# A change to a kernel

A Trainium2 kernel in raw Bass. Each change is traced through the code before it is run; then its result is given, and at the end why.

## The inputs

The reference program's inputs, by name, type and shape:

~~~text
L0_attn_x: float32 [2, 2048, 128]
L0_attn_W_in: float32 [642, 128]
L0_attn_conv_w: float32 [384, 1, 4]
L0_attn_conv_b: float32 [384]
L0_attn_A_log: float32 [2]
L0_attn_dt_bias: float32 [2]
L0_attn_D_skip: float32 [2]
L0_attn_W_out: float32 [128, 256]
L0_ffn_w_gate: float32 [128, 8]
L0_ffn_w_noise: float32 [128, 8]
L0_ffn_Wd: float32 [8, 128, 64]
L0_ffn_bd: float32 [8, 64]
L0_ffn_Wu: float32 [8, 64, 128]
L0_ffn_bu: float32 [8, 128]
L1_attn_W_q: float32 [128, 128]
L1_ffn_router_w: float32 [8, 128]
L1_ffn_w1: float32 [8, 512, 128]
L1_ffn_b1: float32 [8, 512]
L1_ffn_w2: float32 [8, 128, 512]
L1_ffn_b2: float32 [8, 128]
~~~

## The kernel

This version passes the check below. Parts that the changes do not touch are left out, as marked.

~~~python
from contextlib import ExitStack
import concourse.bass as bass
from concourse import mybir
F32 = mybir.dt.float32
F32R = mybir.dt.float32r
ALU = mybir.AluOpType
ACT = mybir.ActivationFunctionType
AX = mybir.AxisListType
P = 128
TILE = 512
CH = TILE // P
NT = 8
NB = 2
NCHUNK = NT * CH
H = 2
N = 64
TAPS = 4
HIST = TAPS - 1
NE = 8
M0 = 4
FT = 4
EPS = 1e-5
# ... lines 23 to 25 left out
class Steps:
    def __init__(self, sem, per):
        self.sem, self.per = sem, per
    def begin(self, t, k=0):
        self.base, self.k = t * self.per, k
    def inc(self, ins):
        ins.then_inc(self.sem, 1)
        self.k += 1
    def wait(self, eng, back=0):
        eng.wait_ge(self.sem, self.base + self.k - back)
    def then(self, eng, op, *args, **named):
        if self.k:
            self.wait(eng)
        self.inc(op(*args, **named))
    def end(self):
        assert self.k == self.per, (self.sem, self.k, self.per)
def weave(*parts):
    parts = list(parts)
    while parts:
        for p in list(parts):
            if next(p, parts) is parts:
                parts.remove(p)
# ... lines 48 to 63 stand in the diff
        do(i, i % 2)
    with fori(2, NT // 2) as j:
        do(2 * j, 0)
        do(2 * j + 1, 1)
    for i in range(NT, NT + 3):
        do(i, i % 2)
# ... lines 70 to 81 stand in the diff
def build_kernel(nc, x, xT, W_inT, conv_w, conv_b, A_log, dt_bias, D_skip, W_outT, w_gate, WdT, bd,
                 Wu, bu, Wq, router_wT, w1T, b1, w2T, b2, const, sel, out):
    ctx = ExitStack()
    with ctx:
        def sb(name, shape, dt=F32):
            return ctx.enter_context(nc.sbuf_tensor(name, shape, dt))
        def bank(name):
            return ctx.enter_context(nc.psum_tensor(name, [P, 512], F32))
        def sem(name):
            return ctx.enter_context(nc.semaphore(name))
        x_sb = sb("x_sb", [P, CH, P])
        xT_sb = sb("xT_sb", [P, NT, TILE])
        const_sb = sb("const_sb", [P, C_COLS])
        convw_sb = sb("convw_sb", [P, 3, TAPS])
        convb_sb = sb("convb_sb", [P, 3])
# ... lines 97 to 106 left out
        wraw = sb("wraw", [P, 2, TILE])
# ... lines 108 to 113 left out
        w_hi = sb("w_hi", [P, 2, NE * FT * P], F32R)
        w_lo = sb("w_lo", [P, 2, NE * FT * P], F32R)
        sel_r = sb("sel_r", [2 * NE, M0 * P + NE * P], F32R)
        bu_r = sb("bu_r", [2 * NE, 2, P], F32R)
        b2_r = sb("b2_r", [2 * NE, 2, P], F32R)
        dtv = sb("dtv", [P, NCHUNK, H])
# ... lines 120 to 126 stand in the diff
        raw = sb("raw", [P, 3, HIST + TILE])
        hist = [sb(f"hist{b}", [P, 3, HIST]) for b in range(NB)]
        acc = sb("acc", [P, 3, TILE])
        BC = [sb(f"BC{b}", [P, TILE]) for b in range(NB)]
        xs = [sb(f"xs{b}", [P, H, TILE]) for b in range(NB)]
        z2 = [sb(f"z2{b}", [P, H, TILE]) for b in range(NB)]
        C0 = [sb("C0", [N, TILE])] * NB
        cur = [sb(f"cur{b}", [P, CH, H, 5]) for b in range(NB)]
        dAU = sb("dAU", [P, H, CH, P])
        E = sb("E", [P, H, CH, P])
# ... lines 137 to 143 left out
        yg = z2
        x1 = [sb(f"x1{b}", [P, CH, P]) for b in range(NB)]
        x1T = sb("x1T", [P, TILE])
        x1T_hi, x1T_lo = sb("x1T_hi", [P, TILE], F32R), sb("x1T_lo", [P, TILE], F32R)
# ... lines 148 to 151 left out
        sel1_sb = E[0:2 * NE, :, :, :].rearrange("p h c q -> p (h c q)")
        x2 = sb("x2", [P, CH, P])
        x2T = xT_sb
# ... lines 155 to 160 stand in the diff
                      ("kmax", [P, CH]), ("oh1", [P, CH, NE]), ("oh2", [P, CH, NE]),
                      ("d", [P, CH]), ("e2", [P, CH]), ("g", [P, CH, NE]), ("sum", [P, CH]))]
                 for k in ("ra", "rb")}
        g16 = {k: sb(f"g16{k}", [P, CH, 2 * NE], F32R) for k in ("ra", "rb")}
        gT = sb("gT", [2 * NE, TILE], F32R)
        KI = [sb(f"KI{b}", [P, P]) for b in range(NB)]
# ... lines 167 to 177 left out
        oT = [dAU[:, h, :, :].rearrange("p c q -> p (c q)") for h in range(H)]
        o_sb = x2
        ps = [bank(f"ps{i}") for i in range(8)]
        ps4 = [p[:, :].rearrange("p (c q) -> p c q", c=CH) for p in ps]
        s_in0 = sem("s_in0")
        s_in = sem("s_in")
# ... lines 184 to 190 stand in the diff
        s_xhi, s_xlo = sem("s_xhi"), sem("s_xlo")
# ... lines 192 to 211 stand in the diff
        A_XT, A_H0, A_H1, A_H2, A_H3, A_GT = range(1, 7)
        s_moeD = sem("s_moeD")
        D_LG, D_B0, D_B1, D_B2, D_B3 = range(1, 6)
        s_tail = sem("s_tail")
        s_x2T, s_G = sem("s_x2T"), sem("s_G")
        s_x1hi, s_x1lo = sem("s_x1hi"), sem("s_x1lo")
        s_rt = {"ra": Steps(sem("s_ra"), 19), "rb": Steps(sem("s_rb"), 23)}
        s_rexp = {k: sem(f"s_{k}e") for k in ("ra", "rb")}
# ... lines 220 to 238 left out
        def apart(eng):
            eng.sem_inc(s_apart, 1)
# ... lines 241 to 247 left out
        def _(sp_):
            sp_.dma_start(const_sb[:], const).then_inc(s_in0, 16)
            sp_.dma_start(small_sb[:, 0, :], A_log).then_inc(s_in0, 16)
            sp_.dma_start(small_sb[:, 1, :], dt_bias).then_inc(s_in0, 16)
            sp_.dma_start(small_sb[:, 2, :], D_skip).then_inc(s_in0, 16)
            sp_.dma_start(Win_sb, W_inT).then_inc(s_in0, 16)
            sp_.dma_start(xT_sb[:, 0:4, :], xT[:, 0:4, :]).then_inc(s_in0, 16)
            sp_.dma_start(xT_sb[:, 4:8, :], xT[:, 4:8, :]).then_inc(s_in0, 16)
            for dst, src in ((convw_sb, conv_w), (convb_sb, conv_b), (Wout_sb, W_outT),
# ... lines 257 to 259 left out
                sp_.dma_start(dst[:], src).then_inc(s_in, 16)
            sp_.dma_start(Wd_sb, WdT).then_inc(s_in, 16)
            sp_.dma_start(sel0_sb, sel[:, 0:M0 * P]).then_inc(s_in, 16)
# ... lines 263 to 269 stand in the diff
                if later(t, 1):
                    sp_.wait_ge(s_ssd, 11 * (t - 1) + S_SC)
                    sp_.wait_ge(s_Cs, 2 * t)
                sp_.dma_start(C0[b][:], BC[b][N:2 * N, :]).then_inc(s_C0, 16)
                if later(t, 1):
                    sp_.wait_ge(s_ln["ln1"][0].sem, s_ln["ln1"][0].per * (t - 1) + 1)
                sp_.dma_start(x_sb[:], x[:, bass.ds(CH * t, CH), :]).then_inc(s_x, 16)
            for t in range(NT):
                tile(t, t % NB)
            def store(u):
                sp_.wait_ge(s_ln["ln4"][0].sem, s_ln["ln4"][0].per * (u + 1))
                sp_.dma_start(out[:, bass.ds(CH * u, CH), :], o_sb[:]).then_inc(s_out, 16)
            for u in range(NT):
                store(u)
            sp_.wait_ge(s_out, 16 * NT)
        LN_RES = 1
# ... lines 286 to 291 stand in the diff
                st.inc(nc.vector.bn_stats(bn[:, c, :], src[:, c, :]))
                yield
            for c in range(CH):
                st.wait(dve, back=CH - 1)
                apart(dve)
                ins = nc.vector.bn_aggr(mv[:, c, :], bn[:, c, :])
                if c == CH - 1:
                    ins.then_inc(s_ln[k][1], 1)
# ... lines 300 to 302 left out
        def ln_norm(dve, k, t, src, dst):
            st, rsem = s_ln[k][0], s_ln[k][2]
            _, mv, rstd = stats[k]
            st.begin(t, 1 + CH + CH - 1)
            dve.wait_ge(rsem, 2 * (t + 1))
            for c in range(CH):
                st.inc(nc.vector.tensor_scalar(dst[:, c, :], src[:, c, :], mv[:, c, 0:1],
                                               rstd[:, c:c + 1], ALU.subtract, ALU.mult))
                yield
# ... lines 312 to 322 stand in the diff
            return v.unsqueeze(1).to_broadcast([P, CH, NE])
        def router_dve(dve, k, t, logits, emptied=None):
            st, e = s_rt[k], s_rexp[k]
            lg, m1, m2, key, kmax, oh1, oh2, d, e2, g, tot = route[k]
            V = nc.vector
            st.begin(t)
            ins = V.tensor_copy(lg[:], logits)
            if emptied is not None:
                ins.then_inc(emptied, 1)
                dve.wait_ge(emptied, 5 * t + D_LG)
# ... lines 333 to 384 left out
        def router_act(act, k, t, d_at, g_at=None):
            e, d, e2, g = s_rexp[k], route[k][7], route[k][8], route[k][9]
            act.wait_ge(s_rt[k].sem, s_rt[k].per * t + d_at)
            nc.scalar.activation(e2[:], d[:], ACT.Exp).then_inc(e, 1)
            if g_at is not None:
                act.wait_ge(s_rt[k].sem, s_rt[k].per * t + g_at)
                nc.scalar.activation(g[:], g[:], ACT.Exp).then_inc(e, 1)
        @block.tensor
        def _(pe):
            pe.wait_ge(s_in0, 16 * 7)
            for n in range(NCHUNK):
                mm = pe.matmul(ps[7][:, n * H:(n + 1) * H], xT_sb[:, n // CH, (n % CH) * P:(n % CH + 1) * P],
                               Win_sb[:, 640:642], start=True, stop=True)
            mm.then_inc(s_p0["pe"], 1)
            pe.wait_ge(s_p0["dve"], 1)
            flat = dA[:, :, :].rearrange("p n h -> p (n h)")
            pe.matmul(ps[6][:, 0:H * NCHUNK], tri, flat, start=True, stop=True)
            pe.matmul(ps[5][:, 0:H * NCHUNK], ones, flat, start=True, stop=True).then_inc(s_p0["pe"], 1)
# ... lines 403 to 408 stand in the diff
                    pe.wait_ge(s_xlo, t + 1)
                if i >= 2:
                    pe.wait_ge(s_raw, 3 * t + i - 1)
                elif later(t, 1):
                    pe.wait_ge(s_z, 2 * t - 1 + i)
                c = slice(w * P, (w + 1) * P)
                mm3(pe, ps[(b + i) % 2][:, :], Win_hi[:, c], Win_lo[:, c], x_hi[b][:], x_lo[b][:]
                    ).then_inc(s_proj, 1)
            def ssd(t, b, k):
                if k < H:
                    h = k
                    pe.wait_ge(s_conv, 3 * t + 2 + h)
# ... lines 421 to 427 stand in the diff
                    pe.wait_ge(s_dAU, 2 * t + h + 1)
                    if h == 1:
                        pe.wait_ge(s_exp, 2 * t + 1)
                    elif later(t, 1):
                        pe.wait_ge(s_state.sem, s_state.per * t)
                    pe.matmul(ps[2][:, :], ones, dAU[:, h, :, :], start=True, stop=True
                              ).then_inc(s_ssd, 1)
                elif k == 2:
                    pe.wait_ge(s_xdt, 2 * t + 2)
                    apart(pe)
                    for c in range(CH):
                        mm = pe.transpose(ps4[3][:, c, 0:N], BC[b][0:N, c * P:(c + 1) * P],
                                          ident[0:N, 0:N])
# ... lines 441 to 447 stand in the diff
                    mm.then_inc(s_ssd, 1)
                elif k < 5:
                    h = k - 3
                    pe.wait_ge(s_Bw, 2 * t + h + 1)
                    if h == 0:
                        pe.wait_ge(s_exp, 2 * t + 2)
                    else:
                        pe.wait_ge(s_state.sem, s_state.per * t + 1 + CH)
                    for c in range(CH):
                        mm = pe.matmul(ps4[2][0:N, c, :], Bw[:, h, c, :], xdt[:, h, c, :],
                                       start=True, stop=True)
                    mm.then_inc(s_ssd, 1)
                elif k < 7:
                    h = k - 5
                    pe.wait_ge(s_M, 2 * t + h + 1)
                    pe.wait_ge(s_Cs, 2 * t + h + 1)
                    pe.wait_ge(s_state.sem, s_state.per * t + 1 + CH * (h + 1))
# ... lines 465 to 468 left out
                    for c in range(CH):
                        pe.matmul(ps4[5][:, c, :], xdt[:, h, c, :], M[:, h, c, :], start=True, stop=False)
                        mm = pe.matmul(ps4[5][:, c, :], state[:, h, c, :],
                                       Cs[:, h, c * P:(c + 1) * P], start=False, stop=True)
# ... lines 473 to 502 stand in the diff
                                pe.wait_ge(s_x2T, t)
                            else:
# ... lines 505 to 530 stand in the diff
                        for m in range(M0):
                            pe.matmul(B4[:, c, :], h0[:, m, q], Wu_sb[:, m, :], start=m == 0, stop=False)
                        pe.matmul(B4[:, c, :], gT[:, q], bu_r[:, 0, :], start=False, stop=False)
                        mm = pe.matmul(B4[:, c, :], gT[:, q], bu_r[:, 1, :], start=False, stop=True)
# ... lines 535 to 545 stand in the diff
                    for c in range(CH):
                        mm = pe.matmul(B[:, 0:P], x2[:, c, :], x2[:, c, :], start=c == 0,
# ... lines 548 to 554 stand in the diff
            pe.wait_ge(s_G, NT)
            for b in range(NB):
                mm = pe.matmul(ps[b][:, 0:P], Wq_sb[:], G[b][:], start=True, stop=True)
            mm.then_inc(s_KIp, 1)
            pe.wait_ge(s_KI, 1)
            def prepare(u, b, piece):
                if piece == 0:
# ... lines 562 to 564 left out
                    for c in range(CH):
                        mm = pe.matmul(A4[:, c, :], x2T_cur[:, c * P:(c + 1) * P], KI[b][:], start=True,
                                       stop=True)
                elif piece == 1:
                    pe.wait_ge(s_ln["ln3"][0].sem, s_ln["ln3"][0].per * (u + 1))
                    if later(u, 2):
                        pe.wait_ge(s_ln["ln4"][0].sem, s_ln["ln4"][0].per * (u - 2) + LN_RES)
                    for c in range(CH):
                        mm = pe.transpose(B4[:, c, :], x3[b][:, c, :], ident)
                elif piece == 2:
                    pe.wait_ge(s_x3T, u + 1)
                    for c in range(CH):
                        mm = pe.matmul(A[:, c * NE:(c + 1) * NE], x3T[:, c * P:(c + 1) * P], rw_sb[:],
                                       start=True, stop=True)
                elif piece == 3:
                    pe.wait_ge(s_rt["rb"].sem, s_rt["rb"].per * (u + 1))
                    for c in range(CH):
                        mm = pe.transpose(B4[0:2 * NE, c, :], g16["rb"][:, c, :].bitcast(F32), ident)
                else:
                    pe.wait_ge(s_w16T, u + 1)
                    pe.matmul(A[:, :], b2_r[:, 0, :], w16T[b][:], start=True, stop=False)
                    mm = pe.matmul(A[:, :], b2_r[:, 1, :], w16T[b][:], start=False, stop=True)
                mm.then_inc(s_pre, 1)
            def finish(u, b):
                pe.wait_ge(s_sum, 8 * (u + 1))
                for c in range(CH):
                    mm = pe.transpose(ps4[7][:, c, :], oT[b][:, c * P:(c + 1) * P], ident)
                mm.then_inc(s_fin, 1)
            LAG = 2
            def experts(u, b, last=False, first=False):
# ... lines 595 to 606 left out
                def down(q):
# ... lines 608 to 613 left out
                    mm = mm3(pe, ps[3 + e % 2][:, :], w_hi[:, 1, r], w_lo[:, 1, r], h1_hi[i],
                             h1_lo[i], start=f == 0, stop=f == FT - 1)
                    mm.then_inc(s_down, 1)
# ... lines 617 to 620 left out
                for q in range(NE * FT):
# ... lines 622 to 625 left out
                        finish(u - 1, 1 - b)
                    if q in PE_AT and not last:
# ... lines 628 to 634 stand in the diff
                experts(2 * v + 2, 0)
            experts(NT - 1, 1, last=True)
            finish(NT - 1, 1)
        @block.scalar
        def _(act):
            S = nc.scalar
            act.wait_ge(s_in0, 16 * 7)
            S.activation(expA[:], small_sb[:, 0, :], ACT.Exp).then_inc(s_p0["act"], 1)
            act.wait_ge(s_absv, 1)
            S.activation(sp[1][:], sp[1][:], ACT.Exp, scale=-1.0).then_inc(s_p0["act"], 1)
# ... lines 645 to 665 stand in the diff
                    S.activation(z2[b][:, k - 3, :], ps[(b + k) % 2][:, :], ACT.Tanh, scale=0.5
                                 ).then_inc(s_zt, 1)
                if k == 2:
                    act.wait_ge(s_raw, 3 * t + 3)
                    act.wait_ge(s_hist, 2 * t + 1)
                    S.activation(hist[b][:, :, :], raw[:, :, TILE:TILE + HIST], ACT.Copy
# ... lines 672 to 726 stand in the diff
                A, B = ps[6], ps[7]
                if piece == 1:
# ... lines 729 to 731 left out
                    S.activation(x3T, B[:, :], ACT.Copy).then_inc(s_x3T, 1)
                elif piece == 2:
                    router_act(act, "rb", u, 13, 14)
                elif piece == 3:
                    act.wait_ge(s_pre, 5 * u + Q_GT)
                    S.activation(w16T[b][:], B[0:2 * NE, :], ACT.Copy).then_inc(s_w16T, 1)
                elif piece == 4:
# ... lines 739 to 741 left out
                    S.activation(oT[b], A[:, :], ACT.Copy).then_inc(s_acc0, 1)
# ... lines 743 to 765 left out
        def _(dve):
# ... lines 767 to 776 left out
            v_, u_, s_, s2, q_ = sp
# ... lines 778 to 800 left out
            V.tensor_copy(cols[:, :, :, K_DA], dA[:]).then_inc(s_p0["dve"], 1)
# ... lines 802 to 809 left out
            for dst, src in ((bu_r, bu_sb), (b2_r, b2_sb)):
                do(V.tensor_copy(dst[:, 0, :], src[:]))
                do(V.tensor_tensor(dst[:, 1, :], src[:], dst[:, 0, :].bitcast(F32), ALU.subtract))
# ... lines 813 to 833 stand in the diff
                    yield
# ... lines 835 to 849 stand in the diff
                    dst = BC[b][:, :] if i == 0 else xs[b][:, i - 1, :]
                    V.scalar_tensor_tensor(out=dst, in0=dst, scalar=1.0, in1=acc[:, i, :],
                                           op0=ALU.add, op1=ALU.mult).then_inc(s_conv, 1)
                    yield
            def ssd(t, b, k):
                if k < H:
# ... lines 856 to 862 stand in the diff
                    V.tensor_tensor(xdt[:, h, :, :], ps4[3],
# ... lines 864 to 877 stand in the diff
                        dve.wait_ge(s_ssd, 11 * (t - 1) + S_Y1)
                    s_state.inc(V.tensor_copy(state[:, :, 0, :], carry[b][:]))
                    yield
                    dve.wait_ge(s_ssd, 11 * t + S_TB)
                    for h in range(H):
                        V.tensor_tensor(Bw[:, h, :, :], ps4[3][:, :, 0:N],
                                        cur[b][:, :, h, K_REST:K_REST + 1].to_broadcast([P, CH, N]),
                                        ALU.mult).then_inc(s_Bw, 1)
                        yield
                    dve.wait_ge(s_ssd, 11 * t + S_SC)
                    for h in range(H):
                        dve.wait_ge(s_mask, 2 * t + h + 1)
                        V.tensor_tensor(M[:, h, :, :], ps4[4], E[:, h, :, :], ALU.mult
                                        ).then_inc(s_M, 1)
# ... lines 892 to 905 left out
                elif k < 7:
                    h = k - 5
                    dve.wait_ge(s_ssd, 11 * t + (S_Y0, S_Y1)[h])
                    V.scalar_tensor_tensor(out=yd[b][:, h, :], in0=xs[b][:, h, :],
                                           scalar=small_sb[:, 2, h:h + 1], in1=ps[5][:, :],
                                           op0=ALU.mult, op1=ALU.add).then_inc(s_yd, 1)
                    yield
                else:
                    st = s_ln["ln1"][0]
                    st.begin(t)
                    dve.wait_ge(s_ssd, 11 * t + S_OUT)
                    dve.wait_ge(s_x, 16 * (t + 1))
# ... lines 918 to 930 stand in the diff
                    route_a[0] = router_dve(dve, "ra", t,
                                            ps[7][:, 0:CH * NE].rearrange("p (c e) -> p c e", c=CH),
                                            s_moeD)
# ... lines 934 to 953 stand in the diff
                    if later(t, 1):
                        dve.wait_ge(s_tail, 2 * t)
                    st.inc(V.tensor_tensor(x2[:], ps4[7], x1[b][:], ALU.add))
                    yield
# ... lines 958 to 971 stand in the diff
            V.tensor_tensor(KI[0][:], ps[0][:, 0:P], ident, ALU.add)
            V.tensor_tensor(KI[1][:], ps[1][:, 0:P], ident, ALU.add).then_inc(s_KI, 1)
            def layernorm3(u, b):
                st = s_ln["ln3"][0]
                st.begin(u)
                dve.wait_ge(s_pre, 5 * u + Q_ATT)
                if later(u, 2):
                    dve.wait_ge(s_ln["ln4"][0].sem, s_ln["ln4"][0].per * (u - 2) + LN_RES)
# ... lines 980 to 1032 left out
            experts(NT - 1, 1, last=True)
            weave(finish(NT - 1, 1))
        @block.gpsimd
        def _(pool):
            L = nc.gpsimd
# ... lines 1038 to 1044 stand in the diff
            def decays(t, b):
                if later(t, 2):
                    pool.wait_ge(s_exp, 2 * (t - 1))
                    pool.wait_ge(s_state.sem, s_state.per * (t - 1))
                apart(pool)
                L.tensor_copy(cur[b][:], cols[:, bass.ds(CH * t, CH), :, :]).then_inc(s_cur, 1)
                pool.wait_ge(s_cur, t + 1)
                for h in range(H):
                    if later(t, 1):
                        pool.wait_ge(s_ssd, 11 * (t - 1) + (S_ROW0, S_ROW1)[h])
                    L.tensor_tensor(dAU[:, h, :, :], tri.unsqueeze(1).to_broadcast([P, CH, P]),
                                    cur[b][:, :, h, K_DA:K_DA + 1].to_broadcast([P, CH, P]), ALU.mult
                                    ).then_inc(s_dAU, 1)
            def parts(src, hi, lo, hisem, losem, n):
                apart(pool)
# ... lines 1060 to 1083 stand in the diff
                    pool.wait_ge(s_exp, 2 * t + h + 1)
                    apart(pool)
                    L.affine_select(out=E[:, h, :, :], in_=E[:, h, :, :], compare_op=ALU.is_ge, fill=0.0,
# ... lines 1087 to 1089 left out
                    L.tensor_tensor(Cs[:, h, :], C0[b][:], Cs[:, h, :], ALU.mult).then_inc(s_Cs, 1)
                elif k in (5, 6):
# ... lines 1092 to 1094 left out
                    L.tensor_tensor(yg[b][:, h, :], yd[b][:, h, :], z2[b][:, h, :], ALU.mult
                                    ).then_inc(s_yg, 1)
# ... lines 1097 to 1115 stand in the diff
            def prepare(u, b, piece):
                if piece == 0:
                    if later(u, 1):
                        pool.wait_ge(s_pre, 5 * (u - 1) + Q_ATT)
                    else:
                        pool.wait_ge(s_x2T, NT)
# ... lines 1122 to 1213 left out
~~~

## The check

Each version is built for the chip and then run in the instruction-level simulator with its race detector on. The run must end, and the outputs must be finite and agree with the reference within bounds. A version can fail by a data race, a semaphore race, a deadlock, NaN or inf, wrong values, a read of memory that it has not written, or a refusal by the build. The simulator fills memory that was never written with NaN and refuses most reads of bytes that still belong to an earlier tile.

## Change 1, to the kernel above

~~~diff
--- before.py
+++ after.py
@@ -48,16 +48,16 @@
 def advance(part, n):
     for _ in range(n):
         next(part, None)
-FRONT, SSD, MOE, TAIL = range(4)
+SPLIT, FRONT, SSD, MOE, TAIL = range(5)
 ROUND = (
-    ((SSD, 0), (FRONT, 0), (TAIL, 0), (MOE, 0)),
-    ((SSD, 1), (FRONT, 1), (TAIL, 1), (MOE, 1)),
-    ((SSD, 2), (FRONT, 2), (MOE, 2)),
-    ((SSD, 3), (FRONT, 3), (MOE, 3)),
-    ((SSD, 4), (FRONT, 4), (MOE, 4)),
-    ((SSD, 5), (MOE, 5)),
-    ((SSD, 6), (MOE, 6)),
-    ((SSD, 7), (MOE, 7)),
+    ((SPLIT, 0, 0), (SSD, 7, 2), (MOE, 7, 3), (SSD, 0, 1)),
+    ((FRONT, 0, 0), (SSD, 1, 1), (MOE, 0, 2), (MOE, 8, 3)),
+    ((SSD, 2, 1), (MOE, 9, 3), (FRONT, 1, 0), (MOE, 1, 2)),
+    ((SSD, 3, 1), (FRONT, 2, 0), (MOE, 2, 2), (TAIL, 0, 3)),
+    ((TAIL, 1, 3), (SSD, 4, 1), (FRONT, 3, 0), (MOE, 3, 2)),
+    ((SSD, 5, 1), (FRONT, 4, 0), (MOE, 4, 2)),
+    ((SSD, 6, 1), (MOE, 5, 2), (FRONT, 5, 0)),
+    ((MOE, 6, 2), (FRONT, 6, 0)),
 )
 def rounds(fori, do):
     for i in range(4):
@@ -70,12 +70,12 @@
 def in_round(i, b, stages):
     for group in ROUND:
         calls = []
-        for stage, k in group:
-            t = i - stage
+        for stage, k, behind in group:
+            t = i - behind
             if isinstance(i, int) and not 0 <= t < NT:
                 continue
             if stages[stage] is not None:
-                calls.append((stages[stage], t, (b + stage) % 2, k))
+                calls.append((stages[stage], t, (b + behind) % 2, k))
         yield calls
 def later(t, n):
     return not isinstance(t, int) or t >= n
@@ -120,7 +120,7 @@
         dA = sb("dA", [P, NCHUNK, H])
         sp = [sb(f"sp{i}", [P, NCHUNK, H]) for i in range(5)]
         expA = sb("expA", [P, H])
-        K_DT, K_DA, K_NCS, K_REST, K_TOT = range(5)
+        K_DT, K_DA, K_CS, K_REST, K_TOT = range(5)
         cols = sb("cols", [P, NCHUNK, H, 5])
         x_hi = [sb(f"x_hi{b}", [P, TILE], F32R) for b in range(NB)]
         x_lo = [sb(f"x_lo{b}", [P, TILE], F32R) for b in range(NB)]
@@ -155,6 +155,7 @@
         G = [sb(f"G{b}", [P, P]) for b in range(NB)]
         stats = {k: (sb(f"bn{k}", [P, CH, 6]), sb(f"mv{k}", [P, CH, 2]), sb(f"rstd{k}", [P, CH]))
                  for k in ("ln1", "ln2", "ln3", "ln4")}
+        shift = {k: sb(f"shift{k}", [P, CH]) for k in ("ln1", "ln2")}
         half = sb("half", [P, CH])
         route = {k: [sb(f"{k}{n}", s) for n, s in
                      (("lg", [P, CH, NE]), ("m1", [P, CH]), ("m2", [P, CH]), ("key", [P, CH, NE]),
@@ -184,7 +185,7 @@
         s_wraw, s_x = sem("s_wraw"), sem("s_x")
         s_prep = sem("s_prep")
         s_wd0, s_wd = sem("s_wd0"), sem("s_wd")
-        s_w = Steps(sem("s_w"), 4)
+        s_whi, s_w = sem("s_whi"), sem("s_w")
         s_p0 = {e: sem(f"s_p0_{e}") for e in ("pe", "act", "dve")}
         s_absv = sem("s_absv")
         s_p0chain = sem("s_p0chain")
@@ -192,20 +193,21 @@
         s_cur, s_dAU = sem("s_cur"), sem("s_dAU")
         s_proj = sem("s_proj")
         s_hist, s_raw, s_zt = sem("s_hist"), sem("s_raw"), sem("s_zt")
-        s_tap = Steps(sem("s_tap"), 12)
+        s_tap = Steps(sem("s_tap"), 9)
         s_th = sem("s_th")
         s_conv = sem("s_conv")
         s_z = sem("s_z")
         s_C0 = sem("s_C0")
         s_ssd = sem("s_ssd")
         S_TX0, S_ROW0, S_TX1, S_ROW1, S_TB, S_SC, S_INC0, S_INC1, S_Y0, S_Y1, S_OUT = range(1, 12)
-        s_diff = Steps(sem("s_diff"), CH * H)
+        s_cs = sem("s_cs")
         s_exp, s_mask, s_Cs = sem("s_exp"), sem("s_mask"), sem("s_Cs")
         s_xdt, s_Bw, s_M = sem("s_xdt"), sem("s_Bw"), sem("s_M")
         s_state = Steps(sem("s_state"), 1 + CH * H)
         s_yd, s_yg = sem("s_yd"), sem("s_yg")
-        s_ln = {k: (Steps(sem(f"s_{k}"), 1 + CH + (CH - 1) + CH), sem(f"s_{k}v"), sem(f"s_{k}r"))
-                for k in ("ln1", "ln2", "ln3", "ln4")}
+        s_ln = {k: (Steps(sem(f"s_{k}"), 1 + CH + (CH - 1) + (CH if k in ("ln3", "ln4") else 0)),
+                    sem(f"s_{k}v"), sem(f"s_{k}r")) for k in ("ln1", "ln2", "ln3", "ln4")}
+        s_norm = {k: sem(f"s_{k}n") for k in ("ln1", "ln2")}
         s_moe = sem("s_moe")
         E_XT, E_LG, E_H0, E_H1, E_H2, E_H3, E_GT, E_B0, E_B1, E_B2, E_B3, E_OUT = range(1, 13)
         s_moeA = sem("s_moeA")
@@ -263,7 +265,7 @@
             sp_.dma_start(sel1_sb, sel[:, M0 * P:]).then_inc(s_in, 16)
             def tile(t, b):
                 if later(t, 1):
-                    sp_.wait_ge(s_w.sem, 4 * t)
+                    sp_.wait_ge(s_w, 2 * t)
                 sp_.dma_start(wraw[:, 0, :], w1T[:, bass.ds(t * TILE, TILE)]).then_inc(s_wraw, 16)
                 sp_.dma_start(wraw[:, 1, :], w2T[:, bass.ds(t * TILE, TILE)]).then_inc(s_wraw, 16)
                 sp_.wait_ge(s_conv, 3 * t + 1)
@@ -286,6 +288,8 @@
         def ln_stats(dve, k, t, src):
             st = s_ln[k][0]
             bn, mv, _ = stats[k]
+            if k in s_norm and later(t, 1):
+                dve.wait_ge(s_ln[k][2], 4 * t)
             for c in range(CH):
                 if c == 0:
                     st.wait(dve)
@@ -312,11 +316,26 @@
             st.end()
         def ln_pool(pool, k, t):
             bn, mv, rstd = stats[k]
+            L, r, per = nc.gpsimd, s_ln[k][2], 4 if k in s_norm else 2
             pool.wait_ge(s_ln[k][1], t + 1)
+            if k in s_norm and later(t, 1):
+                pool.wait_ge(s_norm[k], t)
             apart(pool)
-            nc.gpsimd.tensor_scalar(rstd[:], mv[:, :, 1], EPS, None, ALU.add).then_inc(s_ln[k][2], 1)
-            pool.wait_ge(s_ln[k][2], 2 * t + 1)
-            nc.gpsimd.tensor_tensor(rstd[:], rstd[:], half[:], ALU.pow).then_inc(s_ln[k][2], 1)
+            L.tensor_scalar(rstd[:], mv[:, :, 1], EPS, None, ALU.add).then_inc(r, 1)
+            if k in s_norm:
+                L.tensor_scalar(shift[k][:], mv[:, :, 0], -1.0, None, ALU.mult).then_inc(r, 1)
+            pool.wait_ge(r, per * t + 1)
+            L.tensor_tensor(rstd[:], rstd[:], half[:], ALU.pow).then_inc(r, 1)
+            if k in s_norm:
+                pool.wait_ge(r, per * t + 3)
+                L.tensor_tensor(shift[k][:], shift[k][:], rstd[:], ALU.mult).then_inc(r, 1)
+        def ln_act(act, k, t, x):
+            act.wait_ge(s_ln[k][2], 4 * (t + 1))
+            for c in range(CH):
+                apart(act)
+                ins = nc.scalar.activation(x[:, c, :], x[:, c, :], ACT.Identity,
+                                           scale=stats[k][2][:, c:c + 1], bias=shift[k][:, c:c + 1])
+            ins.then_inc(s_norm[k], 1)
         def over_e(v):
             return v[:, :].unsqueeze(2).to_broadcast([P, CH, NE])
         def over_c(v):
@@ -403,6 +422,8 @@
             pe.wait_ge(s_p0["act"], 4)
             pe.wait_ge(s_prep, 1)
             def front(t, b, i):
+                if i >= 5:
+                    return
                 w = (4, 2, 3, 0, 1)[i]
                 if i == 0:
                     pe.wait_ge(s_xhi, t + 1)
@@ -421,7 +442,7 @@
                     if h == 1:
                         pe.wait_ge(s_xdt, 2 * t + h)
                     elif later(t, 1):
-                        pe.wait_ge(s_ln["ln1"][0].sem, s_ln["ln1"][0].per * (t - 1) + LN_RES)
+                        pe.wait_ge(s_Bw, 2 * t)
                     for c in range(CH):
                         mm = pe.transpose(ps4[3][:, c, :], xs[b][:, h, c * P:(c + 1) * P], ident)
                     mm.then_inc(s_ssd, 1)
@@ -441,7 +462,7 @@
                     mm.then_inc(s_ssd, 1)
                     pe.wait_ge(s_C0, 16 * (t + 1))
                     if later(t, 1):
-                        pe.wait_ge(s_M, 2 * t)
+                        pe.wait_ge(s_ln["ln1"][0].sem, s_ln["ln1"][0].per * (t - 1) + LN_RES)
                     for c in range(CH):
                         q = slice(c * P, (c + 1) * P)
                         mm = pe.matmul(ps4[4][:, c, :], BC[b][0:N, q], C0[b][:, q], start=True, stop=True)
@@ -473,30 +494,31 @@
                     mm.then_inc(s_ssd, 1)
                 else:
                     pe.wait_ge(s_yg, 2 * t + 2)
+                    pe.wait_ge(s_M, 2 * t + 2)
                     for c in range(CH):
                         for h in range(H):
-                            mm = pe.matmul(ps4[3][:, c, :], yg[b][:, h, c * P:(c + 1) * P],
+                            mm = pe.matmul(ps4[4][:, c, :], yg[b][:, h, c * P:(c + 1) * P],
                                            Wout_sb[:, h, :], start=h == 0, stop=h == 1)
                     mm.then_inc(s_ssd, 1)
             A, B, A4, B4 = ps[6], ps[7], ps4[6], ps4[7]
             def moe(t, b, k):
-                if k == 0:
-                    pe.wait_ge(s_ln["ln1"][0].sem, s_ln["ln1"][0].per * (t + 1))
+                if k == 1:
+                    pe.wait_ge(s_norm["ln1"], t + 1)
                     if later(t, 1):
                         pe.wait_ge(s_moeD, 5 * t)
                     for c in range(CH):
                         mm = pe.transpose(A4[:, c, :], x1[b][:, c, :], ident)
                     mm.then_inc(s_moe, 1)
-                elif k == 1:
+                elif k == 2:
                     pe.wait_ge(s_moeA, 6 * t + A_XT)
                     if later(t, 1):
-                        pe.wait_ge(s_G, t)
+                        pe.wait_ge(s_ln["ln2"][0].sem, s_ln["ln2"][0].per * (t - 1) + LN_RES)
                     for c in range(CH):
                         mm = pe.matmul(B[:, c * NE:(c + 1) * NE], x1T[:, c * P:(c + 1) * P], wgate_sb[:],
                                        start=True, stop=True)
                     mm.then_inc(s_moe, 1)
-                elif k < 4:
-                    for m in (0, 1) if k == 2 else (2, 3):
+                elif k in (3, 4):
+                    for m in (0, 1) if k == 3 else (2, 3):
                         if m == 0:
                             pe.wait_ge(s_x1lo, t + 1)
                             if later(t, 1):
@@ -505,26 +527,28 @@
                                 pe.wait_ge(s_wd, 1)
                         elif m == 1:
                             pe.wait_ge(s_moeD, 5 * t + D_LG)
+                            if later(t, 1):
+                                pe.wait_ge(s_G, t)
                         else:
                             pe.wait_ge(s_moeA, 6 * t + A_H0 + m - 2)
                         r = slice(m * P, (m + 1) * P)
                         mm3(pe, (A if m % 2 == 0 else B)[:, :], Wd_hi[:, r], Wd_lo[:, r], x1T_hi[:],
                             x1T_lo[:]).then_inc(s_moe, 1)
-                elif k == 4:
+                elif k == 6:
                     pe.wait_ge(s_rt["ra"].sem, s_rt["ra"].per * (t + 1))
                     pe.wait_ge(s_moeA, 6 * t + A_H2)
                     for c in range(CH):
                         mm = pe.transpose(A4[0:2 * NE, c, :], g16["ra"][:, c, :].bitcast(F32), ident)
                     mm.then_inc(s_moe, 1)
-                elif k < 7:
-                    for m in (0, 1) if k == 5 else (2, 3):
+                elif k in (7, 8):
+                    for m in (0, 1) if k == 7 else (2, 3):
                         if m == 0:
                             pe.wait_ge(s_moeA, 6 * t + A_GT)
                         if m > 1:
                             pe.wait_ge(s_moeD, 5 * t + D_B0 + m - 2)
                         pe.matmul((B if m % 2 == 0 else A)[:, :], sel_r[:, m * P:(m + 1) * P], gT[:],
                                   start=True, stop=True).then_inc(s_moe, 1)
-                else:
+                elif k == 9:
                     pe.wait_ge(s_moeD, 5 * t + D_B3)
                     for c in range(CH):
                         q = slice(c * P, (c + 1) * P)
@@ -535,11 +559,13 @@
                     mm.then_inc(s_moe, 1)
             def tail(t, b, k):
                 if k == 1:
-                    pe.wait_ge(s_ln["ln2"][0].sem, s_ln["ln2"][0].per * (t + 1))
+                    pe.wait_ge(s_norm["ln2"], t + 1)
                     if isinstance(t, int) and t == NT - 1:
                         pe.wait_ge(s_moeD, 5 * NT)
+                        pe.wait_ge(s_ln["ln2"][0].sem, s_ln["ln2"][0].per * (NT - 1) + LN_RES)
                     else:
                         pe.wait_ge(s_moeA, 6 * (t + 1) + A_XT)
+                        pe.wait_ge(s_moeD, 5 * (t + 1) + D_LG)
                     for c in range(CH):
                         mm = pe.transpose(A4[:, c, :], x2[:, c, :], ident)
                     mm.then_inc(s_tail, 1)
@@ -548,7 +574,7 @@
                                        stop=c == CH - 1)
                     mm.then_inc(s_tail, 1)
             def round_(i, b):
-                for calls in in_round(i, b, (front, ssd, moe, tail)):
+                for calls in in_round(i, b, (None, front, ssd, moe, tail)):
                     for f, *a in calls:
                         f(*a)
             rounds(pe.Fori, round_)
@@ -628,7 +654,7 @@
                         prepare(u + 1, 1 - b, PE_AT.index(q))
             for piece in range(5):
                 prepare(0, 0, piece)
-            pe.wait_ge(s_w.sem, 4 * NT)
+            pe.wait_ge(s_w, 2 * NT)
             experts(0, 0, first=True)
             with pe.Fori(0, NT // 2 - 1) as v:
                 experts(2 * v + 1, 1)
@@ -645,21 +671,29 @@
             act.wait_ge(s_p0["pe"], 2)
             ps6v = ps[6][:, 0:H * NCHUNK].rearrange("p (n h) -> p n h", h=H)
             ps5v = ps[5][:, 0:H * NCHUNK].rearrange("p (n h) -> p n h", h=H)
-            S.activation(cols[:, :, :, K_NCS], ps6v, ACT.Copy, scale=-1.0).then_inc(s_p0["act"], 1)
+            S.activation(cols[:, :, :, K_CS], ps6v, ACT.Copy).then_inc(s_p0["act"], 1)
             S.activation(cols[:, :, :, K_TOT], ps5v, ACT.Copy).then_inc(s_p0["act"], 1)
             act.wait_ge(s_p0["dve"], 2)
             S.activation(cols[:, :, :, K_REST], cols[:, :, :, K_REST], ACT.Exp).then_inc(s_p0["act"], 1)
             S.activation(cols[:, :, :, K_TOT], cols[:, :, :, K_TOT], ACT.Exp).then_inc(s_p0["act"], 1)
-            def split(t, b):
+            def split(t, b, k):
                 if later(t, 2):
                     act.wait_ge(s_proj, 5 * (t - 1))
                 S.activation(x_hi[b][:], xT_sb[:, bass.ds(t, 1), :].rearrange("p o q -> p (o q)"),
                              ACT.Copy).then_inc(s_xhi, 1)
+                if later(t, 1):
+                    act.wait_ge(s_tap.sem, s_tap.per * t)
+                S.activation(raw[:, :, 0:HIST], hist[b][:, :, :], ACT.Copy).then_inc(s_hist, 1)
             def front(t, b, k):
                 if k < 3:
                     act.wait_ge(s_proj, 5 * t + k + 1)
+                    if later(t, 1):
+                        act.wait_ge(s_conv, 3 * t - 2 + k)
+                    apart(act)
+                    S.activation(acc[:, k, :], ps[(b + k) % 2][:, :], ACT.Identity,
+                                 scale=convw_sb[:, k, HIST:TAPS], bias=convb_sb[:, k:k + 1])
                     S.activation(raw[:, k, HIST:], ps[(b + k) % 2][:, :], ACT.Copy).then_inc(s_raw, 1)
-                else:
+                elif k < 5:
                     act.wait_ge(s_proj, 5 * t + k + 1)
                     if later(t, 2):
                         act.wait_ge(s_ssd, 11 * (t - 2) + S_OUT)
@@ -672,55 +706,68 @@
                                  ).then_inc(s_hist, 1)
                 if 1 <= k < 4:
                     i = k - 1
-                    act.wait_ge(s_tap.sem, 12 * t + 4 * (i + 1))
+                    act.wait_ge(s_tap.sem, s_tap.per * t + (TAPS - 1) * (i + 1))
                     if later(t, 2):
                         act.wait_ge(s_ssd, 11 * (t - 2) + S_SC)
                         act.wait_ge(s_C0, 16 * (t - 1))
                         act.wait_ge(s_yg, 2 * (t - 1))
                     S.activation(BC[b][:, :] if i == 0 else xs[b][:, i - 1, :], acc[:, i, :], ACT.Tanh
                                  ).then_inc(s_th, 1)
+                if k >= 5:
+                    if k == 5:
+                        act.wait_ge(s_wraw, 32 * (t + 1))
+                    S.activation(w_hi[:, k - 5, bass.ds(t * TILE, TILE)], wraw[:, k - 5, :], ACT.Copy
+                                 ).then_inc(s_whi, 1)
             def ssd(t, b, k):
                 if k < H:
-                    act.wait_ge(s_diff.sem, 8 * t + 4 * k + 4)
+                    if k == 0:
+                        act.wait_ge(s_cur, t + 1)
+                    act.wait_ge(s_ssd, 11 * t + (S_ROW0, S_ROW1)[k])
+                    if later(t, 1):
+                        act.wait_ge(s_ssd, 11 * (t - 1) + (S_Y0, S_Y1)[k])
+                    for c in range(CH):
+                        apart(act)
+                        ins = S.activation(E[:, k, c, :], ps4[2][:, c, :], ACT.Relu, scale=-1.0,
+                                           bias=cur[b][:, c, k, K_CS:K_CS + 1])
+                    ins.then_inc(s_cs, 1)
                     S.activation(Cs[:, k, :], ps[2][0:N, :], ACT.Exp)
-                    S.activation(E[:, k, :, :], E[:, k, :, :], ACT.Exp).then_inc(s_exp, 1)
+                    act.wait_ge(s_cs, 2 * t + k + 1)
+                    S.activation(E[:, k, :, :], E[:, k, :, :], ACT.Exp, scale=-1.0).then_inc(s_exp, 1)
             A, B = ps[6], ps[7]
             def moe(t, b, k):
                 if k == 0:
+                    ln_act(act, "ln1", t, x1[b])
+                elif k == 1:
                     act.wait_ge(s_moe, 12 * t + E_XT)
                     if later(t, 1):
                         act.wait_ge(s_moe, 12 * (t - 1) + E_H3)
                         act.wait_ge(s_x1lo, t)
                     S.activation(x1T[:], A[:, :], ACT.Copy).then_inc(s_moeA, 1)
-                elif k in (2, 3):
-                    for m in (0, 1) if k == 2 else (2, 3):
+                    S.activation(x1T_hi[:], A[:, :], ACT.Copy).then_inc(s_x1hi, 1)
+                elif k in (3, 4):
+                    for m in (0, 1) if k == 3 else (2, 3):
                         act.wait_ge(s_moe, 12 * t + E_H0 + m)
                         if m == 0 and later(t, 1):
                             act.wait_ge(s_moe, 12 * (t - 1) + E_OUT)
                         S.activation(h0[:, m, :], (A if m % 2 == 0 else B)[:, :], ACT.Relu,
                                      bias=bd_sb[:, m:m + 1]).then_inc(s_moeA, 1)
-                    if k == 3:
+                    if k == 4:
                         router_act(act, "ra", t, 12)
-                elif k == 4:
+                elif k == 6:
                     act.wait_ge(s_moe, 12 * t + E_GT)
                     S.activation(gT[:], A[0:2 * NE, :], ACT.Copy).then_inc(s_moeA, 1)
             def tail(t, b, k):
-                if k == 1:
+                if k == 0:
+                    ln_act(act, "ln2", t, x2)
+                else:
                     act.wait_ge(s_tail, 2 * t + 1)
                     S.activation(x2T[:, bass.ds(t, 1), :].rearrange("p o q -> p (o q)"), A[:, :],
                                  ACT.Copy).then_inc(s_x2T, 1)
-            def history(t, b):
-                if later(t, 1):
-                    act.wait_ge(s_tap.sem, 12 * t)
-                S.activation(raw[:, :, 0:HIST], hist[b][:, :, :], ACT.Copy).then_inc(s_hist, 1)
             act.wait_ge(s_in, 16 * 14)
             act.wait_ge(s_prep, 1)
             def round_(i, b):
-                if not isinstance(i, int) or i < NT:
-                    split(i, b)
-                    history(i, b)
-                for calls in in_round(i, b, (front, ssd, moe, tail)):
-                    for f, *a in sorted(calls, key=lambda call: call[0] is not front):
+                for calls in in_round(i, b, (split, front, ssd, moe, tail)):
+                    for f, *a in calls:
                         f(*a)
             rounds(act.Fori, round_)
             def prepare(u, b, piece):
@@ -813,21 +860,17 @@
             V.memset(half[:], -0.5).then_inc(s_prep, 1)
             dve.wait_ge(s_prep, 1)
             dve.wait_ge(s_p0["act"], 4)
-            V.tensor_tensor(cols[:, :, :, K_REST], cols[:, :, :, K_TOT], cols[:, :, :, K_NCS], ALU.add
+            V.tensor_tensor(cols[:, :, :, K_REST], cols[:, :, :, K_TOT], cols[:, :, :, K_CS], ALU.subtract
                             ).then_inc(s_p0["dve"], 1)
             def taps(t, b, i):
                 dve.wait_ge(s_raw, 3 * t + i + 1)
                 if i == 0:
                     dve.wait_ge(s_hist, 2 * t + 1)
                     s_tap.begin(t)
-                if later(t, 1):
-                    dve.wait_ge(s_conv, 3 * t - 2 + i)
                 a = acc[:, i, :]
-                s_tap.inc(V.tensor_scalar(a, raw[:, i, 0:TILE], convw_sb[:, i, 0:1],
-                                          convb_sb[:, i:i + 1], ALU.mult, ALU.add))
-                yield
-                for k in range(1, TAPS):
-                    s_tap.wait(dve)
+                for k in range(TAPS - 1):
+                    if k:
+                        s_tap.wait(dve)
                     s_tap.inc(V.scalar_tensor_tensor(out=a, in0=raw[:, i, k:k + TILE],
                                                      scalar=convw_sb[:, i, k:k + 1], in1=a,
                                                      op0=ALU.mult, op1=ALU.add))
@@ -835,15 +878,15 @@
                 if i == 2:
                     s_tap.end()
             def front(t, b, k):
-                if k >= 3:
+                if k < 3:
+                    yield from taps(t, b, k)
+                elif k < 5:
                     i = k - 3
                     dve.wait_ge(s_zt, 2 * t + i + 1)
                     V.scalar_tensor_tensor(out=z2[b][:, i, :], in0=z2[b][:, i, :], scalar=1.0,
                                            in1=ps[(b + k) % 2][:, :], op0=ALU.add, op1=ALU.mult
                                            ).then_inc(s_z, 1)
                     yield
-                if k < 3:
-                    yield from taps(t, b, k)
                 if 1 <= k < 4:
                     i = k - 1
                     dve.wait_ge(s_th, 3 * t + i + 1)
@@ -856,7 +899,6 @@
                     h = k
                     if h == 0:
                         dve.wait_ge(s_cur, t + 1)
-                        s_diff.begin(t)
                     dve.wait_ge(s_ssd, 11 * t + (S_TX0, S_TX1)[h])
                     if later(t, 1):
                         dve.wait_ge(s_ssd, 11 * (t - 1) + (S_Y0, S_Y1)[h])
@@ -864,14 +906,6 @@
                                     cur[b][:, :, h, K_DT:K_DT + 1].to_broadcast([P, CH, P]), ALU.mult
                                     ).then_inc(s_xdt, 1)
                     yield
-                    dve.wait_ge(s_ssd, 11 * t + (S_ROW0, S_ROW1)[h])
-                    for c in range(CH):
-                        s_diff.inc(V.tensor_scalar(E[:, h, c, :], ps4[2][:, c, :],
-                                                   cur[b][:, c, h, K_NCS:K_NCS + 1], 0.0, ALU.add,
-                                                   ALU.min))
-                        yield
-                    if h == 1:
-                        s_diff.end()
                 elif k == 2:
                     s_state.begin(t)
                     if later(t, 1):
@@ -918,13 +952,11 @@
                     if later(t, 2):
                         dve.wait_ge(s_moe, 12 * (t - 2) + E_XT)
                         dve.wait_ge(s_ln["ln2"][0].sem, s_ln["ln2"][0].per * (t - 2) + LN_RES)
-                    st.inc(V.tensor_tensor(x1[b][:], ps4[3], x_sb[:], ALU.add))
+                    st.inc(V.tensor_tensor(x1[b][:], ps4[4], x_sb[:], ALU.add))
                     yield
                     yield from ln_stats(dve, "ln1", t, x1[b])
             def moe(t, b, k):
-                if k == 0:
-                    yield from ln_norm(dve, "ln1", t, x1[b], x1[b])
-                elif k == 1:
+                if k == 2:
                     dve.wait_ge(s_moe, 12 * t + E_LG)
                     if later(t, 1):
                         dve.wait_ge(s_moe, 12 * (t - 1) + E_GT)
@@ -934,20 +966,20 @@
                     for _ in range(6):
                         next(route_a[0])
                         yield
-                elif k in (2, 3):
-                    for _ in range(6 if k == 2 else 7):
+                elif k in (3, 5):
+                    for _ in range(6 if k == 3 else 7):
                         next(route_a[0])
                         yield
-                    if k == 3:
+                    if k == 5:
                         advance(route_a[0], 1)
-                elif k in (5, 6):
-                    for m in (0, 1) if k == 5 else (2, 3):
+                elif k in (7, 8):
+                    for m in (0, 1) if k == 7 else (2, 3):
                         dve.wait_ge(s_moe, 12 * t + E_B0 + m)
                         dve.wait_ge(s_moeA, 6 * t + A_H0 + m)
                         V.tensor_tensor(h0[:, m, :], h0[:, m, :], (ps[7] if m % 2 == 0 else ps[6])[:, :],
                                         ALU.mult).then_inc(s_moeD, 1)
                         yield
-                elif k == 7:
+                elif k == 9:
                     st = s_ln["ln2"][0]
                     st.begin(t)
                     dve.wait_ge(s_moe, 12 * t + E_OUT)
@@ -958,14 +990,12 @@
                     yield from ln_stats(dve, "ln2", t, x2)
             route_a = [None]
             def tail(t, b, k):
-                if k == 0:
-                    yield from ln_norm(dve, "ln2", t, x2, x2)
-                else:
+                if k == 1:
                     dve.wait_ge(s_tail, 2 * t + 2)
                     V.tensor_tensor(G[b][:], G[b][:], ps[7][:, 0:P], ALU.add).then_inc(s_G, 1)
                     yield
             def round_(i, b):
-                for calls in in_round(i, b, (front, ssd, moe, tail)):
+                for calls in in_round(i, b, (None, front, ssd, moe, tail)):
                     weave(*(f(*a) for f, *a in calls))
             rounds(dve.Fori, round_)
             dve.wait_ge(s_KIp, 1)
@@ -1038,7 +1068,7 @@
             pool.wait_ge(s_in0, 16 * 7)
             pool.wait_ge(s_prep, 1)
             pool.wait_ge(s_p0["act"], 6)
-            def split(t, b):
+            def split(t, b, k):
                 xt = xT_sb[:, bass.ds(t, 1), :].rearrange("p o q -> p (o q)")
                 pool.wait_ge(s_xhi, t + 1)
                 L.tensor_tensor(x_lo[b][:], xt, x_hi[b][:].bitcast(F32), ALU.subtract).then_inc(s_xlo, 1)
@@ -1060,24 +1090,14 @@
                 L.tensor_copy(hi, src).then_inc(hisem, 1)
                 pool.wait_ge(hisem, n)
                 L.tensor_tensor(lo, src, hi.bitcast(F32), ALU.subtract).then_inc(losem, 1)
-            def weights(t, k):
-                if k == 0:
-                    s_w.begin(t)
-                    pool.wait_ge(s_wraw, 32 * (t + 1))
-                apart(pool)
-                c = bass.ds(t * TILE, TILE)
-                s_w.inc(L.tensor_copy(w_hi[:, k, c], wraw[:, k, :]))
-                s_w.wait(pool)
-                s_w.inc(L.tensor_tensor(w_lo[:, k, c], wraw[:, k, :], w_hi[:, k, c].bitcast(F32),
-                                        ALU.subtract))
-                if k == 1:
-                    s_w.end()
             def front(t, b, k):
-                if k == 3:
+                if k == 4:
                     decays(t, b)
-                elif k == 4:
-                    weights(t, 0)
-                    weights(t, 1)
+                elif k >= 5:
+                    pool.wait_ge(s_whi, 2 * t + k - 4)
+                    c = bass.ds(t * TILE, TILE)
+                    L.tensor_tensor(w_lo[:, k - 5, c], wraw[:, k - 5, :],
+                                    w_hi[:, k - 5, c].bitcast(F32), ALU.subtract).then_inc(s_w, 1)
             def ssd(t, b, k):
                 if k < H:
                     h = k
@@ -1097,19 +1117,18 @@
                 elif k == 7:
                     ln_pool(pool, "ln1", t)
             def moe(t, b, k):
-                if k == 0:
-                    pool.wait_ge(s_moeA, 6 * t + A_XT)
+                if k == 1:
+                    pool.wait_ge(s_x1hi, t + 1)
                     if later(t, 1):
                         pool.wait_ge(s_moe, 12 * (t - 1) + E_H3)
-                    parts(x1T[:], x1T_hi[:], x1T_lo[:], s_x1hi, s_x1lo, t + 1)
-                elif k == 7:
+                    L.tensor_tensor(x1T_lo[:], x1T[:], x1T_hi[:].bitcast(F32), ALU.subtract
+                                    ).then_inc(s_x1lo, 1)
+                elif k == 9:
                     ln_pool(pool, "ln2", t)
             pool.wait_ge(s_in, 16 * 14)
             parts(Wd_sb, Wd_hi[:], Wd_lo[:], s_wd0, s_wd, 1)
             def round_(i, b):
-                if not isinstance(i, int) or i < NT:
-                    split(i, b)
-                for calls in in_round(i, b, (front, ssd, moe, None)):
+                for calls in in_round(i, b, (split, front, ssd, moe, None)):
                     for f, *a in calls:
                         f(*a)
             rounds(pool.Fori, round_)
~~~

### Trace

**Step 1, the hunks in order.**
- ROUND gains SPLIT, and each entry names how many tiles it is behind. `in_round` takes `t = i - behind` and parity `(b + behind) % 2`.
- `K_NCS` becomes `K_CS`. New: `shift`, `s_whi`, `s_w` (a plain semaphore), `s_cs`, `s_norm`. `s_tap` goes 12 to 9, ln1/ln2 `per` 12 to 8. `s_diff` goes.
- The SP wait on `s_w` is now 2t. `ln_stats`, `ln_pool` and `ln_act` put the ln1/ln2 normalise on ScalarE.
- PE: ps3 and ps4 waits, OUT moved to ps4, MOE renumbered 0..9, tail waits.
- ACT: split plus history, the last conv tap into `acc`, `w_hi`, Relu into E, `x1T_hi`.
- DVE: 3 taps, no diff, no norms for ln1/ln2. Pool: decays at FRONT 4, `w_lo`, `x1T_lo` alone.

**Step 2, ranges and order of rounds.** `rounds` runs i = 0..3, then 4..7 in the loop, then 8..10. The largest lag is 3, so t = 7 is reached at i = 10. In the loop `later` is always true. The smallest t there is 4-3 = 1 for MOE 7-9 (only `later(t,1)`), and 2 for SSD 7 (`later(t,2)`, giving 12·0+E_XT = 1). No wait refers to a tile that does not exist. SSD 7 of i-2 stands before SSD 0 of i-1, so `s_ssd` still counts 11 per tile in order. MOE 7, 8, 9 of i-3 stand before MOE 1 of i-2, so `s_moe`, `s_moeA` and `s_moeD` keep their numbers. The tuples have five places, with None for unused stages.

**Step 3, conv.** ACT writes `acc[:, k]` from PSUM with tap `HIST:TAPS` (index 3) and the bias, then `raw[:, k, HIST:]` with `s_raw`. DVE waits `s_raw >= 3t+i+1`; ScalarE is strict FIFO, so acc has landed too. Does acc still hold tile t-1? `s_conv >= 3t-2+k` is exactly conv k of t-1, its last reader. DVE adds taps 0, 1, 2: nine increments, and `end()` asserts 9. Tanh waits 9t+3(i+1): for i=2, 9t+9. The bank's next writer waits `s_raw`, which follows both reads. The raw history write waits `s_tap >= 9t`. hist[b] of t-2 is ordered by it, since tap 0 of t-1 waited `s_hist >= 2t-1`. Closed.

**Step 4, the decay matrix.** Formerly min(row - cs, 0) then exp; now relu(-row + cs), then exp with scale -1: equal. REST = TOT - CS is equal too. E's earlier reader is M(t-1), and ACT waits `11*(t-1)+S_Y0/S_Y1`, which PE issues after `s_M`. The same wait frees Cs. Exp waits `s_cs >= 2t+k+1`, incremented on the fourth Relu. ps2: ROW1 waits `s_exp >= 2t+1`, after Relu and Cs on ACT. cur[b] is rewritten after `s_exp >= 2(t-1)`, past the Relus of t-2, and `s_state` covers DVE. E also holds `sel1_sb`; ACT enters the rounds only after `s_prep`, incremented behind the printed preparation copies; the copy of sel itself is in left-out lines.

**Step 5, ps3 and ps4.** TX0(t) waits `s_Bw >= 2t`, both Bw reads of t-1. OUT(t) writes ps4 in round t+2 after `s_M >= 2t+2`. SC(t+1) in the same round, group 2, waits ln1 8t+1, DVE's read of OUT. The x1 add reads `ps4[4]`, the right bank.

**Step 6, layer norm.** DVE gives 1+4+3 = 8 on `st` and the last aggregate on v. Pool: r reaches 4t+1 (rstd), 4t+2 (shift), 4t+3 (pow), 4t+4 (mult), with waits at 4t+1 and 4t+3. A Pool instruction finishes only when all eight cores do, and each core takes its shares in order, so 4t+1 means the first one. ACT computes x·rstd - mean·rstd. mv and bn reuse waits r >= 4t; rstd and shift reuse waits `s_norm >= t`. ln3/ln4 keep per 12 and r 2(t+1). Operands are fp32 [P,1] in SBUF, legal for ScalarE.

**Step 7, ps6 read twice.** ACT increments A_XT on the x1T copy and only then reads A again for `x1T_hi`. Can tail(i-3) overwrite A4 meanwhile? It waits `s_moeA` A_XT, which alone would not cover the second read. It also waits `s_norm["ln2"]`, given by TAIL 0 in group 3, after MOE 1 in group 2 on the same FIFO. Where no tail runs (i = 2), H0 waits `s_x1lo`, which follows `s_x1hi`. Closed by `pe.wait_ge(s_norm["ln2"], t + 1)`.

**Step 8, ps7.** LG waits ln2 RES of t-1, so OUT was read. The tail's G matmul waits D_LG of t+1. H1 waits `s_G >= t`, G of t-1, and PE issues TAIL 1 before MOE 3. At t = 7 the tail waits 5·8 and ln2 8·7+1. B0 waits A_GT, after A_H3.

**Step 9, weights.** ACT FRONT 5 waits 32(t+1); `s_whi` becomes 2t+1, 2t+2, and Pool waits 2t+k-4, the same. `s_w` is 2 per tile; SP waits 2t, PE waits 16. SP reaches wraw(t) once ln1 RES of t-2 exists, which is round t, group 0; ACT needs it in group 6. No circle.

**Step 10, deadlock by groups.** Group 0: PE OUT(i-2) needs yg from last round; DVE stats, Pool ln_pool, then ACT MOE 0 in group 1. ACT SSD 0 needs ROW0, behind MOE 7, which needs A_GT of last round. Group 1: PE FRONT 0 precedes SSD 1, as on ACT. Group 2: MOE 9 precedes MOE 1 on PE and Pool; M needs masks from Pool SSD 1, group 1. Group 3: TAIL 0 needs ln_pool ln2 from group 2. Group 5: ACT MOE 4 waits router step 12; if DVE takes that step only in MOE 5, DVE still needs from ACT before it only `s_zt` of FRONT 4, issued before MOE 4. PE MOE 6 comes after MOE 5. The router takes 6+6+7 steps and one advance, as before.

**Step 11, long-lived buffers.** x2 is rewritten after `s_tail >= 2t`. x1[b] after XT and ln2 RES of t-2. z2[b] after OUT of t-2, group 0 against group 4. h0 after E_OUT. x2T slot i-3 is written long after its x was split. Growth is 32 bytes for shift, and semaphores rise by about three.

**Step 12, weighing.** No fault was found. The riskiest access is the second read of ps6 for `x1T_hi`, closed by the wait on `s_norm["ln2"]` and ACT's order. What remains is aliasing in left-out lines. The forecast is a pass.

Verdict before the run: it passes the check (chance of passing: 86 in 100).

### Result

The version passed the check.

## Why change 1 passed

A near version failed with a data race:

~~~text
PsumBankConflict: PSUM bank conflict (core 0): DVE READ(ps7) and the earlier PE WRITE(ps7) both use PSUM bank 7, partitions 0-31, and nothing orders them: the earlier instruction is PE instruction #239 and engine DVE is only synchronized with PE instructions through #235.
Prior Instruction I-500 :  PE Matmult out=[dt.float32@ps7_set:[[512, 128], [1, 128]]] in=[dt.float32@Wu_sb_set+384:[[512, 128], [1, 128]], dt.float32@h0_set+1536:[[2048, 128], [1, 128]]] start_tensor_calc=False stop_tensor_calc=False tile_size=(128, 128) tile_position=(0, 0) 
[cut]
~~~

From that version to this one:

~~~diff
--- before.py
+++ after.py
@@ -53,5 +53,5 @@
     ((SPLIT, 0, 0), (SSD, 7, 2), (MOE, 7, 3), (SSD, 0, 1)),
     ((FRONT, 0, 0), (SSD, 1, 1), (MOE, 0, 2), (MOE, 8, 3)),
-    ((SSD, 2, 1), (FRONT, 1, 0), (MOE, 1, 2), (MOE, 9, 3)),
+    ((SSD, 2, 1), (MOE, 9, 3), (FRONT, 1, 0), (MOE, 1, 2)),
     ((SSD, 3, 1), (FRONT, 2, 0), (MOE, 2, 2), (TAIL, 0, 3)),
     ((TAIL, 1, 3), (SSD, 4, 1), (FRONT, 3, 0), (MOE, 3, 2)),
~~~

The most fragile point is the single counter `s_moe`, whose numbers assume that tile t-1 issues its twelfth increment before tile t issues its first. In the third group of ROUND, `((SSD, 2, 1), (MOE, 9, 3), (FRONT, 1, 0), (MOE, 1, 2))`, PE runs MOE 9 of tile t-1 (the OUT matmuls into ps7) and then MOE 1 of tile t (the `x1` transposes into ps6). DVE's `dve.wait_ge(s_moe, 12 * t + E_OUT)` for tile t-1 asks for 12t, which is then OUT's own increment.

The near version put `(MOE, 1, 2)` before `(MOE, 9, 3)`. The transposes then raise `s_moe` to 12t and OUT gives 12t+1, so DVE may read ps7 while the OUT matmuls still run.

The message agrees. The PE write to ps7 takes `Wu_sb` at +384 and `h0` at +1536, which is m = 3, c = 0 of OUT, instruction #239, while DVE is synchronized only through #235. The DVE reader is likely `V.tensor_tensor(x2[:], ps4[7], x1[b][:], ALU.add)`; the message does not print it.

The deciding rule comes from the code: a counting semaphore does not say which instruction raised it. The Trainium skill's PSUM page adds that two engines in one bank and quadrant at once is a hardware error.

The trace in hindsight. Step 2 decided it: "MOE 7, 8, 9 of i-3 stand before MOE 1 of i-2, so `s_moe`, `s_moeA` and `s_moeD` keep their numbers" is exactly the order that the near version broke. Step 10 repeats it for PE. Step 12 ranked the second read of ps6 as the riskiest access instead; its closure in step 7 holds, by the `s_norm["ln2"]` wait and ScalarE's FIFO order.

The pass settles for the simulator the doubts over aliasing and the copy of `sel` in left-out lines, on which steps 4 and 12 partly rested. A chip run is not run.

To carry over. When a schedule table is reordered and tiles share one counting semaphore, list each engine's increments in issue order within every group and check that the last of the older tile comes before the first of the newer.
